# A change to a kernel

A Trainium2 kernel in raw Bass. Each change is traced through the code before it is run; then its result is given, and at the end why.

## The inputs

From the reference program:

~~~python
kernel_name = 'mk_vit_tower_d2_tok_img256_r4_1a9884'
~~~

The reference program's inputs, by name, type and shape:

~~~text
x: float32 [128, 128, 64, 3]
L0_tok_ln0_g: float32 [192]
L0_tok_ln0_b: float32 [192]
L0_tok_ln1_g: float32 [128]
L0_tok_ln1_b: float32 [128]
L0_tok_conv1_w: float32 [128, 128, 5, 3]
L0_tok_conv1_b: float32 [128]
L0_tok_conv2_w: float32 [128, 128, 5, 2]
L0_tok_conv2_b: float32 [128]
L0_tok_conv3_w: float32 [256, 128, 5, 2]
L0_tok_conv3_b: float32 [256]
L0_tok_out_w: float32 [128, 64]
L0_tok_out_b: float32 [64]
L0_attn_conv_w: float32 [64, 64, 5]
L0_attn_conv_b: float32 [64]
L0_attn_sqrt_beta: float32 [1, 1, 64]
L0_attn_ln_w: float32 [64]
L0_attn_ln_b: float32 [64]
L0_attn_q_w: float32 [64, 64]
L0_attn_q_b: float32 [64]
L0_attn_k_w: float32 [64, 64]
L0_attn_k_b: float32 [64]
L0_attn_v_w: float32 [64, 64]
L0_attn_v_b: float32 [64]
L0_attn_out_w: float32 [64, 64]
L0_attn_out_b: float32 [64]
L0_attn_gammas: float32 [8, 1, 1]
L0_ffn_router_w: float32 [8, 64]
L0_ffn_w1: float32 [8, 64, 64]
L0_ffn_b1: float32 [8, 64]
L0_ffn_w2: float32 [8, 64, 64]
L0_ffn_b2: float32 [8, 64]
L1_attn_W_Q: float32 [256, 64]
L1_attn_W_K: float32 [64, 64]
L1_attn_W_V: float32 [64, 64]
L1_attn_wq: float32 [4, 64]
L1_attn_wk: float32 [64]
L1_attn_wv: float32 [64]
L1_attn_Wg0: float32 [64, 128]
L1_attn_bg0: float32 [64]
L1_attn_Wg1: float32 [64, 128]
L1_attn_bg1: float32 [64]
L1_attn_Wout: float32 [64, 128]
L1_attn_bout: float32 [64]
L1_ffn_route_id: int32 [64]
L1_ffn_Wi: float32 [128, 64]
L1_ffn_bi: float32 [128]
L1_ffn_Wr: float32 [2, 16, 128, 128]
L1_ffn_br: float32 [2, 16, 128]
L1_ffn_Ws: float32 [2, 1, 128, 128]
L1_ffn_bs: float32 [2, 1, 128]
L1_ffn_Wo: float32 [64, 128]
L1_ffn_bo: float32 [64]
~~~

## The kernel

This version passes the check below. Parts that the changes do not touch are left out, as marked.

~~~python
from contextlib import ExitStack
import concourse.bass as bass
import numpy as np
from concourse import mybir
F32 = mybir.dt.float32
BF16 = mybir.dt.bfloat16
I32 = mybir.dt.int32
ALU = mybir.AluOpType
ACT = mybir.ActivationFunctionType
AX_X = mybir.AxisListType.X
B, T, J, D = 128, 128, 64, 64
PAIRS = B // 2
HALF = T // 2
H0, DK = 8, 8
SL, SH = H0 * HALF, H0 * T
SA = SL + SH
NEXP = 8
NH1, C1, WIN, ROT = 4, 64, 16, 16
QB = 32
NBLK = 2 * T // QB
KW = QB + WIN
HID, NRT = 128, 16
EPS = 1e-5
def after(eng, sem, count):
    if isinstance(count, int) and count <= 0:
        return
    eng.wait_ge(sem, count)
def after_all(eng, carrier, *waits):
    for sem, n in waits:
        after(eng, sem, n)
    if any(not isinstance(n, int) for _, n in waits):
        carrier()
def each_pair(eng, depth, body, unroll=2):
    peel = max(unroll, -(-depth // unroll) * unroll)
    for t in range(peel):
        body(t, t % unroll, lambda d, t=t: 0 <= t - d)
    with eng.Fori(peel, PAIRS - unroll + 1, unroll) as i:
        for k in range(unroll):
            body(i + k if k else i, k, lambda d: True)
    for t in range(PAIRS, PAIRS + depth):
        body(t, t % unroll, lambda d, t=t: t - d < PAIRS)
def last(count):
    return min(count, PAIRS) if isinstance(count, int) else count
def tower(nc, a, out):
    ctx = ExitStack()
    with ctx:
        def sb(name, shape, dt=F32, c=ctx):
            return c.enter_context(nc.sbuf_tensor(name, shape, dt))
        stage_sems = []
        def sem(name):
            stage_sems.append(nc.alloc_semaphore(name))
            return stage_sems[-1]
        def end_stage():
            nc.clear_and_free_semaphores(list(stage_sems))
            stage_sems.clear()
            nc.all_engine_barrier()
        psum = ctx.enter_context(nc.psum_tensor("psum", [128, 8, 512], F32))
        h_all = sb("h_all", [128, PAIRS, 2, D])
        ident = sb("ident", [128, 128])
        setup = sem("setup")
        st = Stage(nc, a, out, sb, sem, psum, h_all, ident)
        with nc.Block() as block:
            @block.sync
            def _(sp):
                sp.dma_start(ident[:], a["c_ident"]).then_inc(setup, 16)
                sp.wait_ge(setup, 16)
# ... lines 67 to 83 stand in the diff
        self.psum, self.h_all, self.ident = psum, h_all, ident
def token_stage(st, c):
    nc, a, psum, h_all, ident = st.nc, st.a, st.psum, st.h_all, st.ident
    def sb(n, s, dt=F32):
        return st.sb(n, s, dt, c)
    def sem(n):
        return st.sem(n)
    w1 = sb("w1", [128, 15, 128])
    w2 = sb("w2", [128, 10, 128])
# ... lines 93 to 95 left out
    ln1 = sb("ln1", [128, 2, 2, J])
# ... lines 97 to 114 left out
    scrap = sb("scrap_t", [128, 1])
    stats = sb("stats_t", [128, 8, 6])
    mv = sb("mv_t", [128, 8, 2])
    lnv = sb("lnv_t", [128, 8])
    rstd = sb("rstd_t", [128, 8])
    p1, p2, p3, pT, pO = (psum[:, k] for k in range(5))
# ... lines 121 to 123 left out
    loaded, zeroed = sem("tok_loaded"), sem("tok_zeroed")
    folded, bias_mm = sem("tok_folded"), sem("tok_bias_mm")
    x_loaded = [sem("x_loaded0"), sem("x_loaded1")]
# ... lines 127 to 130 left out
    res_turned, resT_ready, projected, h_written = sem("res_turned"), sem("resT_ready"), sem("projected"), sem("h_written")
    consts = [(w1[:], a["w1"]), (w2[:], a["w2"]), (w3[:], a["w3"]), (bias[:], a["conv_bias"]),
# ... lines 133 to 137 left out
        def _(sp):
            for dst, src in consts:
                sp.dma_start(dst, src).then_inc(loaded, 16)
            def body(t, par, live):
                if live(0) and not (isinstance(t, int) and t >= PAIRS):
                    after(sp, scaled, t - 1)
                    sp.dma_start(xin[:, par], a["x"][bass.ds(2 * t, 2)].rearrange("g t k -> t g k")).then_inc(x_loaded[par], 16)
            each_pair(sp, 0, body)
        @block.gpsimd
        def _(pool):
            for buf in (cin1, cin2, cin3):
                pool.memset(buf[:], 0.0).then_inc(zeroed, 1)
            pool.memset(mv[:], 1.0).then_inc(zeroed, 1)
            pool.memset(ones[:], 1.0).then_inc(zeroed, 1)
# ... lines 152 to 297 left out
def distance_attention_stage(st, c):
    nc, a, psum, h_all, ident = st.nc, st.a, st.psum, st.h_all, st.ident
    def sb(n, s, dt=F32):
        return st.sb("at_" + n, s, dt, c)
    def sem(n):
        return st.sem("at_" + n)
# ... lines 304 to 315 left out
    hcur = sb("hcur", [128, 2, D])
    xh = sb("xh", [128, 2, 128])
    xT = sb("xT", [65, 2, 4 + T])
    hidn = sb("hidn", [128, 2, 128])
    hT = sb("hT", [65, 2, T])
    QT = sb("QT", [128, 2, 2 * T])
    KT = sb("KT", [128, 2, 4, 2 * T])
    V9 = sb("V9", [128, 4, 2, H0, DK + 1])
    VL = sb("VL", [128, 4, H0 // 2, 2, 2 * (DK + 1)])
    P = sb("P", [128, SA])
    E = sb("E", [128, 2, SA])
    R = sb("R", [128, SA + 1])
    mx = sb("mx", [128, 2, 16])
    rT = sb("rT", [128, 16])
    PTL, PTH = sb("PTL", [128, H0 // 2, 128]), sb("PTH", [128, H0, 128])
# ... lines 331 to 333 left out
    scrap = sb("scrap", [128, 1])
    stats, mv, lnv, rstd = sb("stats", [128, 4, 6]), sb("mv", [128, 4, 2]), sb("lnv", [128, 4]), sb("rstd", [128, 4])
    S2 = [psum[:, 3 * p:3 * p + 3].rearrange("p b n -> p (b n)") for p in range(2)]
    X, Y = psum[:, 6], psum[:, 7]
    O = Y[:, 0:288].rearrange("p (n g e) -> p n g e", g=2, e=DK + 1)
# ... lines 339 to 344 left out
    consts = [(convw[:], a["a_conv"]), (beta[:], a["a_beta"].partition_broadcast(65)), (wraw[:], a["a_w"]), (lnw[:], a["a_lnw"]),
              (lnb_sel[:], a["a_lnb"]), (wo[:], a["a_wo"]), (gam[:], a["a_gam"].partition_broadcast(128)), (posg[:], a["c_pos"]),
              (cont[:], a["c_cont"].partition_broadcast(128)), (E[:, 0, 0:512], a["c_maskl"]), (E[:, 0, 512:1024], a["c_maskh"]),
              (rowm[:], a["c_rowm"])]
    def parts(ap):
        return (ap[:, 0:SL].rearrange("p (h k) -> p h k", h=H0), ap[:, SL:SA].rearrange("p (h k) -> p h k", h=H0))
    def spread(col, k):
        return col.unsqueeze(2).to_broadcast([128, H0, k])
    with nc.Block() as block:
        @block.sync
        def _(sp):
            for dst, src in consts:
                sp.dma_start(dst, src).then_inc(loaded, 16)
        @block.gpsimd
        def _(pool):
            pool.memset(xT[:], 0.0).then_inc(zeroed, 1)
            pool.wait_ge(zeroed, 1)
            for k, (buf, v) in enumerate(((xT[64:65], 1.0), (hT[64:65], 1.0), (aT[64:65], 1.0), (KT[:], 0.0), (V9[:], 1.0), (VL[:], 0.0),
                                          (R[:, SA:SA + 1], 0.0), (mv[:], 1.0), (xh[:], 0.0), (hidn[:], 0.0), (att[:], 0.0),
                                          (VL[0:64].rearrange("p r h s e -> p (r h) s e")[:, :, 0], 1.0),
                                          (VL[64:128].rearrange("p r h s e -> p (r h) s e")[:, :, 1], 1.0))):
                pool.memset(buf, v).then_inc(zeroed, 1)
                pool.wait_ge(zeroed, k + 2)
        @block.vector
        def _(dve):
            def carry():
                dve.tensor_copy(scrap[:], ident[:, 0:1])
            dve.wait_ge(loaded, 16 * len(consts))
# ... lines 373 to 398 left out
            def body(t, par, live):
                p0, p1 = par % 2, 1 - par % 2
                def to(d):
                    return last(t + 1 - d if d < 1 else t - (d - 1) if d > 1 else t)
                if live(0):
                    dve.tensor_copy(hcur[:], h_all[:, bass.ds(t, 1)].rearrange("p u s d -> p (u s) d")).then_inc(s["h_copied"], 1)
# ... lines 405 to 407 left out
                    i.then_inc(s["stats1"], 1)
                    after_all(dve, carry, (s["stats1"], to(0)))
                    for k in range(2):
                        i = dve.bn_aggr(mv[:, k], stats[:, k])
                    i.then_inc(s["var1"], 1)
                    after(dve, s["rstd1"], to(0))
# ... lines 414 to 419 stand in the diff
                        r = slice(64 * g, 64 * g + 64)
                        i = dve.reciprocal(rs[r], O[r, :, g, DK])
                    i.then_inc(s["recip2"], 1)
                    after(dve, s["recip2"], to(5))
                    dve.tensor_tensor(rs[:], rs[:], rowm[:], ALU.mult).then_inc(s["rs_ready"], 1)
                    after(dve, s["rs_ready"], to(5))
                    for g in range(2):
                        r = slice(64 * g, 64 * g + 64)
# ... lines 428 to 477 stand in the diff
                        i = dve.reciprocal(rT[:, 8 * k:8 * k + 8], ap[:, :, 0])
                    i.then_inc(s["recip1"], 1)
                    dve.tensor_tensor(E[:, p0], R[:, 1:SA + 1], posg[:], ALU.mult).then_inc(s["dist1"], 1)
                    after(dve, s["recip1"], to(2))
                    after(dve, s["dist1"], to(2))
# ... lines 483 to 488 stand in the diff
            act.preload_act_table_set("natural_log_exp_and_others")
            act.wait_ge(loaded, 16 * len(consts))
# ... lines 491 to 493 left out
            act.activation(gtmp[:], gtmp[:], ACT.Exp, scale=-1.0).then_inc(g_step, 1)
            act.wait_ge(g_step, 2)
            act.activation(gtmp[:], gtmp[:], ACT.Ln, bias=1.0).then_inc(g_step, 1)
            def turned(t, r):
                after(act, s["pt_turned"], (t - 4) * 3 + r + 1)
                if r == 0:
                    after(act, s["pv_done"], t - 4)
                    act.activation(PTL[:].rearrange("p h n -> p (h n)"), Y, ACT.Copy).then_inc(s["pt_ready"], 1)
                else:
                    act.activation(PTH[:, 4 * r - 4:4 * r].rearrange("p h n -> p (h n)"), Y, ACT.Copy).then_inc(s["pt_ready"], 1)
            def body(t, par, live):
                p0, p1 = par % 2, 1 - par % 2
                def to(d):
                    return last(t + 1 - d if d < 1 else t - (d - 1) if d > 1 else t)
                if live(3):
                    after(act, s["d_ready"], to(3))
                    act.activation(E[:, p1], E[:, p1], ACT.Ln).then_inc(s["ln_d"], 1)
                if live(0):
                    after(act, s["var1"], to(0))
                    act.activation(lnv[:, 0:2], mv[:, 0:2, 1], ACT.Ln, bias=EPS).then_inc(s["ln1"], 1)
                if live(0):
                    after(act, s["ln1"], to(0))
                    act.activation(rstd[:, 0:2], lnv[:, 0:2], ACT.Exp, scale=-0.5).then_inc(s["rstd1"], 1)
                if live(3):
                    after(act, s["ln_d"], to(3))
                    act.activation(E[:, p1], E[:, p1], ACT.Exp, scale=0.5).then_inc(s["exp_d"], 1)
                if live(3):
                    after(act, s["exp_d"], to(3))
                    act.activation(E[:, p1], E[:, p1], ACT.Exp, scale=-1.0).then_inc(s["eff_ready"], 1)
                if live(1):
# ... lines 524 to 555 stand in the diff
                    ins.then_inc(s["k_ready"], 1)
                    after(act, s["v_done"], to(1))
                    act.activation(V9[:, (par - 1) % 4, :, :, 0:DK], S2[p1][:, 1024:1152].rearrange("p (g h e) -> p g h e", g=2, h=H0), ACT.Copy)
                    for u in range(2):
                        r = slice(64 * u, 64 * u + 64)
# ... lines 561 to 566 stand in the diff
                    act.activation(P[:], E[:, p1], ACT.Exp).then_inc(s["p_ready"], 1)
            each_pair(act, 5, body, 4)
        @block.tensor
        def _(pe):
            pe.wait_ge(loaded, 16 * len(consts))
            pe.wait_ge(zeroed, 14)
            pe.matmul(X[0:65, 0:512], lnb_sel[:], wraw[0:64, 0:512], start=True, stop=True)
            pe.matmul(Y[0:65, 0:64], lnb_sel[:], wraw[0:64, 512:576], start=True, stop=True).then_inc(fold_mm, 1)
            pe.wait_ge(fold, 16)
            def turn(t, r):
                if r == 0:
                    after(pe, s["p_ready"], t - 3)
                    after(pe, s["q_ready"], last(t - 1))
                    after(pe, s["att_ready"], t - 4)
                else:
                    after(pe, s["pt_ready"], (t - 4) * 3 + r)
                for n in range(4):
                    i = pe.transpose(Y[:, 128 * n:128 * n + 128], P[:, 512 * r + 128 * n:512 * r + 128 * n + 128], ident[:])
                i.then_inc(s["pt_turned"], 1)
            def body(t, par, live):
                p0, p1 = par % 2, 1 - par % 2
                def to(d):
                    return last(t + 1 - d if d < 1 else t - (d - 1) if d > 1 else t)
                if live(1):
                    after(pe, s["hid_ready"], to(1))
                    after(pe, s["h_written"], to(6))
# ... lines 593 to 608 stand in the diff
                        for g in range(2):
                            for tap in range(5):
                                i = pe.matmul(X[64 * g:64 * g + 64, 64 * k:64 * k + 64], xT[:, g, HALF * k + tap:HALF * k + tap + HALF],
# ... lines 612 to 618 stand in the diff
                    hTf = hT[:].rearrange("p g n -> p (g n)")
# ... lines 620 to 630 stand in the diff
                    after(pe, s["h_written"], to(6))
                    for k in range(2):
                        i = pe.transpose(X[:, 128 * k:128 * k + 128], att[:, k], ident[:])
                    i.then_inc(s["a_turned"], 1)
                if live(1):
                    after(pe, s["pt_ready"], 3 * to(4))
                    after(pe, s["q_ready"], to(2))
                    for k in range(2):
                        i = pe.matmul(Y[:, 256 * k:256 * k + 256], waug[:, 128 * k:128 * k + 128], hTf, start=True, stop=True)
                    i.then_inc(s["q_done"], 1)
                if live(5):
                    after(pe, s["aT_ready"], to(5))
# ... lines 643 to 658 stand in the diff
                    pe.matmul(S[:, 0:512], identb[:], maskl[:], start=True, stop=False, skip_group_check=True)
                    for b in (1, 2):
                        pe.matmul(S[:, 512 * b:512 * b + 512], identb[:], maskh[:], start=True, stop=False, skip_group_check=True)
                    for h in range(H0):
                        for k, base, n in ((0, HALF * h, HALF), (1, SL + T * h, T)):
                            for g in range(2):
# ... lines 665 to 670 stand in the diff
    def sb(n, s, dt=F32):
        return st.sb("moe_" + n, s, dt, c)
    def sem(n):
        return st.sem("moe_" + n)
    NP = NEXP // 2
# ... lines 676 to 696 stand in the diff
            for dst, src in consts:
                sp.dma_start(dst, src).then_inc(loaded, 16)
# ... lines 699 to 830 stand in the diff
        return st.sb("wa_" + n, s, dt, c)
    def sem(n):
        return st.sem("wa_" + n)
# ... lines 834 to 842 left out
    hcur, x, xT = sb("hcur", [128, 2, D]), sb("x", [128, 2, 128]), sb("xT", [D, 2 * T])
# ... lines 844 to 847 left out
    QT, KT = sb("QT", [C1, NBLK, NH1, QB]), sb("KT", [C1, 2, WIN + T])
    mx, P0 = sb("mx", [128, NBLK]), sb("P0", [128, NBLK, KW])
# ... lines 850 to 852 left out
    stats, mv, lnv, rstd = sb("stats", [128, 2, 6]), sb("mv", [128, 2, 2]), sb("lnv", [128, 2]), sb("rstd", [128, 2])
    scrap = sb("scrap", [128, 1])
    p0, pQ, p3, pP, pO = psum[:, 0], psum[:, 1:3], psum[:, 3], psum[:, 4:6], psum[:, 6:8]
# ... lines 856 to 859 left out
    s = {n: sem(n) for n in names}
    loaded, zeroed, fold, fold_mm = sem("loaded"), sem("zeroed"), sem("fold"), sem("fold_mm")
    consts = [(wqkv[:], a["w_qkv"]), (wn[:], a["w_norm"].partition_broadcast(128)), (cosq[:], a["c_cosq"]), (sinq[:], a["c_sinq"]),
              (coso[:], a["c_coso"]), (sino[:], a["c_sino"]), (sq[:, 0], a["c_maskw"]),
              (wg[:], a["w_g"]), (wo4[:], a["w_o"]), (mrow[:], a["w_bout"])]
    with nc.Block() as block:
        @block.sync
        def _(sp):
            for dst, src in consts:
                sp.dma_start(dst, src).then_inc(loaded, 16)
        @block.gpsimd
        def _(pool):
            for k, (buf, v) in enumerate(((x[:], 0.0), (qkv[:, :, :, W:W + 1], 1.0), (KT[:], 0.0), (PZ[:], 0.0), (os[:], 0.0), (OT[64:65], 1.0))):
                pool.memset(buf, v).then_inc(zeroed, 1)
                pool.wait_ge(zeroed, k + 1)
        @block.vector
        def _(dve):
            def carry():
# ... lines 878 to 890 left out
                def to(d):
                    return last(t + 1 - d if d < 1 else t - (d - 1) if d > 1 else t)
# ... lines 893 to 895 left out
                    dve.tensor_copy(hcur[:], h_all[:, bass.ds(t, 1)].rearrange("p u s d -> p (u s) d")).then_inc(s["h_copied"], 1)
# ... lines 897 to 937 left out
                    dve.tensor_reduce(mx[:], sc, AX_X, ALU.max).then_inc(s["max_done"], 1)
# ... lines 939 to 961 left out
                    dve.tensor_tensor(hv, p0[:, 0:128].rearrange("p (s d) -> p s d", s=2), hv, ALU.add).then_inc(s["h_written"], 1)
# ... lines 963 to 978 left out
                def to(d):
                    return last(t + 1 - d if d < 1 else t - (d - 1) if d > 1 else t)
# ... lines 981 to 1038 left out
            def turn(t, rounds):
                for r in rounds:
                    for m in range(4 * r, min(4 * r + 4, 10)):
                        i = pe.transpose(pP[:, r % 2, 128 * (m % 4):128 * (m % 4) + 128], PZ[:, m // 2].rearrange("p g n -> p (g n)")[:, 128 * (m % 2):128 * (m % 2) + 128], ident[:])
                    i.then_inc(s["p_turned"], 1)
            def body(t, par, live):
                def to(d):
                    return last(t + 1 - d if d < 1 else t - (d - 1) if d > 1 else t)
# ... lines 1047 to 1112 left out
    nc, a, psum, h_all, ident, out = st.nc, st.a, st.psum, st.h_all, st.ident, st.out
    def sb(n, s, dt=F32):
        return st.sb("rf_" + n, s, dt, c)
    def sem(n):
        return st.sem("rf_" + n)
# ... lines 1118 to 1122 left out
    hcur, x, xT = sb("hcur", [128, 2, D]), sb("x", [128, 2, 128]), sb("xT", [D, 2 * T])
    H1, H2, H3 = sb("H1", [HID, 2, 2 * T]), sb("H2", [HID, 2 * T]), sb("H3", [HID, 2 * T])
    fin = sb("fin", [128, 2, 2, D])
    stats, mv, lnv, rstd = sb("stats", [128, 2, 6]), sb("mv", [128, 2, 2]), sb("lnv", [128, 2]), sb("rstd", [128, 2])
    scrap = sb("scrap", [128, 1])
    pX, pA, pB, pC, pO = (psum[:, k] for k in range(5))
# ... lines 1129 to 1133 left out
    consts = [(wi[:], a["r_wi"]), (ws[:], a["r_ws"]), (wo[:], a["r_wo"]), (bi[:], a["r_bi"]), (bo[:], a["r_bo"]), (eye[:], a["c_eye"]), (ri[:], a["r_route"])]
# ... lines 1135 to 1187 left out
                    dve.tensor_copy(hcur[:], h_all[:, bass.ds(t, 1)].rearrange("p u s d -> p (u s) d")).then_inc(s["h_copied"], 1)
# ... lines 1189 to 1262 left out
def _host_constants(i):
# ... lines 1264 to 1304 left out
    w1 = np.zeros((128, NEXP // 2, 128), np.float32)
    w2 = np.zeros((128, NEXP // 2, D), np.float32)
    sel = np.zeros((128, NEXP // 2, 128), np.float32)
# ... lines 1308 to 1313 left out
    b2 = np.zeros((128, D), np.float32)
    b2[96:96 + NEXP] = f["L0_ffn_b2"]
    router = np.zeros((128, NEXP), np.float32)
# ... lines 1317 to 1319 left out
    tok = np.zeros((128, 2, 128), np.float32)
# ... lines 1321 to 1328 left out
    to = (p % QB)[:, None] + (64 * (n // 4) + QB * (n % 2))[None]
# ... lines 1330 to 1353 left out
    r["c_eye"] = eye
    r["r_wi"], r["r_bi"] = f["L1_ffn_Wi"].T, f["L1_ffn_bi"][:, None]
    r["r_wo"], r["r_bo"] = f["L1_ffn_Wo"].T, f["L1_ffn_bo"][None]
# ... lines 1357 to 1362 stand in the diff
    from concourse import mybir as _mybir
    from concourse.bass_utils import run_bass_kernel_spmd as _run
    nc = _bacc.Bacc("TRN2", target_bir_lowering=False, num_devices=1)
    host = _host_constants(inputs)
    arrays, args = {}, {}
# ... lines 1368 to 1373 stand in the diff
    return r.results[0]["out_0_dram"]
~~~

## The check

Each version is built for the chip and then run in the instruction-level simulator with its race detector on. The run must end, and the outputs must be finite and agree with the reference within bounds. A version can fail by a data race, a semaphore race, a deadlock, NaN or inf, wrong values, a read of memory that it has not written, or a refusal by the build. The simulator fills memory that was never written with NaN and refuses most reads of bytes that still belong to an earlier tile.

## Change 1, to the kernel above

~~~diff
--- before.py
+++ after.py
@@ -67,17 +67,30 @@
         with ExitStack() as c:
             token_stage(st, c)
         end_stage()
-        with ExitStack() as c:
-            distance_attention_stage(st, c)
-        end_stage()
-        with ExitStack() as c:
-            mixture_stage(st, c)
-        end_stage()
-        with ExitStack() as c:
-            window_attention_stage(st, c)
-        end_stage()
-        with ExitStack() as c:
-            routed_stage(st, c)
+        if a["stop"] >= 2:
+            with ExitStack() as c:
+                distance_attention_stage(st, c)
+            end_stage()
+        if a["stop"] >= 3:
+            with ExitStack() as c:
+                mixture_stage(st, c)
+            end_stage()
+        if a["stop"] >= 4:
+            with ExitStack() as c:
+                window_attention_stage(st, c)
+            end_stage()
+        if a["stop"] >= 5:
+            with ExitStack() as c:
+                routed_stage(st, c)
+        if a["stop"] < 5:
+            dbg = sem("dbg")
+            with nc.Block() as block:
+                @block.sync
+                def _(sp):
+                    for u in range(PAIRS):
+                        for g in range(2):
+                            sp.dma_start(out[2 * u + g].rearrange("(s t) d -> t s d", s=2), h_all[64 * g:64 * g + 64, u]).then_inc(dbg, 16)
+                    sp.wait_ge(dbg, 16 * 128)
 class Stage:
     def __init__(self, nc, a, out, sb, sem, psum, h_all, ident):
         self.nc, self.a, self.out, self.sb, self.sem = nc, a, out, sb, sem
@@ -414,6 +427,19 @@
                     for k in range(2):
                         i = dve.tensor_scalar(xh[:, k, 0:D], hcur[:, k], mv[:, k, 0:1], rstd[:, k:k + 1], ALU.subtract, ALU.mult)
                     i.then_inc(s["x_ready"], 1)
+                if live(2):
+                    after(dve, s["s_done"], to(2))
+                    for k, ap in enumerate(parts(S2[p0])):
+                        i = dve.tensor_reduce(mx[:, 0, 8 * k:8 * k + 8], ap, AX_X, ALU.max)
+                    i.then_inc(s["max1"], 1)
+                    after(dve, s["max1"], to(2))
+                    after(dve, s["p_ready"], to(4))
+                    for k, (ap, e, n) in enumerate(zip(parts(S2[p0]), parts(E[:, p0]), (HALF, T))):
+                        i = dve.tensor_tensor(e, ap, spread(mx[:, 0, 8 * k:8 * k + 8], n), ALU.subtract)
+                    i.then_inc(s["x1_ready"], 1)
+                if live(3):
+                    after(dve, s["eff_ready"], to(3))
+                    dve.scalar_tensor_tensor(out=E[:, p1], in0=E[:, p1], scalar=1e-5, in1=S2[p1], op0=ALU.max, op1=ALU.mult).then_inc(s["s2_done"], 1)
                 if live(5):
                     after(dve, s["pv_done"], to(5))
                     for g in range(2):
@@ -428,50 +454,33 @@
                         i = dve.tensor_tensor(att[r, :, 0:D].rearrange("p s (h e) -> p s h e", h=H0), O[r, :, g, 0:DK].rearrange("p (s h) e -> p s h e", s=2),
                                               rs[r].rearrange("p (s h) -> p s h", s=2).unsqueeze(3).to_broadcast([64, 2, H0, DK]), ALU.mult)
                     i.then_inc(s["att_ready"], 1)
-                if live(2):
-                    after(dve, s["s_done"], to(2))
-                    for k, ap in enumerate(parts(S2[p0])):
-                        i = dve.tensor_reduce(mx[:, 0, 8 * k:8 * k + 8], ap, AX_X, ALU.max)
-                    i.then_inc(s["max1"], 1)
-                    after(dve, s["max1"], to(2))
-                    after(dve, s["p_ready"], to(4))
-                    for k, (ap, e, n) in enumerate(zip(parts(S2[p0]), parts(E[:, p0]), (HALF, T))):
-                        i = dve.tensor_tensor(e, ap, spread(mx[:, 0, 8 * k:8 * k + 8], n), ALU.subtract)
-                    i.then_inc(s["x1_ready"], 1)
-                if live(3):
-                    after(dve, s["eff_ready"], to(3))
-                    dve.scalar_tensor_tensor(out=E[:, p1], in0=E[:, p1], scalar=1e-5, in1=S2[p1], op0=ALU.max, op1=ALU.mult).then_inc(s["s2_done"], 1)
-                if live(0):
-                    after(dve, s["conv_done"], to(0))
-                    for k in range(2):
-                        i = dve.bn_stats(stats[:, 2 + k], X[:, 64 * k:64 * k + 64])
-                    i.then_inc(s["stats2"], 1)
-                    after_all(dve, carry, (s["stats2"], to(0)))
-                    for k in range(2):
-                        i = dve.bn_aggr(mv[:, 2 + k], stats[:, 2 + k])
-                    i.then_inc(s["var2"], 1)
                 if live(3):
                     after(dve, s["s2_done"], to(3))
                     for k, e in enumerate(parts(E[:, p1])):
                         i = dve.tensor_reduce(mx[:, 1, 8 * k:8 * k + 8], e, AX_X, ALU.max)
                     i.then_inc(s["max2"], 1)
                 if live(0):
-                    after(dve, s["rstd2"], to(0))
-                    for k in range(2):
-                        i = dve.tensor_scalar(hidn[:, k, 0:D], X[:, 64 * k:64 * k + 64], mv[:, 2 + k, 0:1], rstd[:, 2 + k:3 + k], ALU.subtract, ALU.mult)
-                    i.then_inc(s["hid_ready"], 1)
+                    after(dve, s["conv_done"], to(0))
+                    for k in range(2):
+                        i = dve.bn_stats(stats[:, 2 + k], X[:, 64 * k:64 * k + 64])
+                    i.then_inc(s["stats2"], 1)
+                    after_all(dve, carry, (s["stats2"], to(0)))
+                    for k in range(2):
+                        i = dve.bn_aggr(mv[:, 2 + k], stats[:, 2 + k])
+                    i.then_inc(s["var2"], 1)
                 if live(3):
                     after(dve, s["max2"], to(3))
                     for k, (e, n) in enumerate(zip(parts(E[:, p1]), (HALF, T))):
                         i = dve.tensor_tensor(e, e, spread(mx[:, 1, 8 * k:8 * k + 8], n), ALU.subtract)
                     i.then_inc(s["x2_ready"], 1)
+                if live(0):
+                    after(dve, s["rstd2"], to(0))
+                    for k in range(2):
+                        i = dve.tensor_scalar(hidn[:, k, 0:D], X[:, 64 * k:64 * k + 64], mv[:, 2 + k, 0:1], rstd[:, 2 + k:3 + k], ALU.subtract, ALU.mult)
+                    i.then_inc(s["hid_ready"], 1)
                 if live(2):
                     after(dve, s["e1_ready"], to(2))
                     dve.tensor_tensor_scan(R[:, 0:SA][:, ::-1], cont[:, ::-1], E[:, p0, ::-1], 0.0, ALU.mult, ALU.add).then_inc(s["scan_done"], 1)
-                if live(5):
-                    after(dve, s["out_done"], to(5))
-                    hv = h_all[:, bass.ds(t - 5, 1)].rearrange("p u s d -> p (u s) d")
-                    dve.tensor_tensor(hv, X[:, 0:128].rearrange("p (s d) -> p s d", s=2), hv, ALU.add).then_inc(s["h_written"], 1)
                 if live(2):
                     after(dve, s["scan_done"], to(2))
                     for k, ap in enumerate(parts(R)):
@@ -483,6 +492,10 @@
                     for k, (e, n) in enumerate(zip(parts(E[:, p0]), (HALF, T))):
                         i = dve.scalar_tensor_tensor(out=e, in0=e, scalar=1e-16, in1=spread(rT[:, 8 * k:8 * k + 8], n), op0=ALU.max, op1=ALU.mult)
                     i.then_inc(s["d_ready"], 1)
+                if live(5):
+                    after(dve, s["out_done"], to(5))
+                    hv = h_all[:, bass.ds(t - 5, 1)].rearrange("p u s d -> p (u s) d")
+                    dve.tensor_tensor(hv, X[:, 0:128].rearrange("p (s d) -> p s d", s=2), hv, ALU.add).then_inc(s["h_written"], 1)
             each_pair(dve, 5, body, 4)
         @block.scalar
         def _(act):
@@ -524,32 +537,30 @@
                     after(act, s["hid_turned"], to(1))
                     act.activation(hT[0:64].rearrange("p g (s t) -> p s g t", s=2),
                                    X[0:64, 0:256].rearrange("p (s g t) -> p s g t", s=2, g=2), ACT.Copy).then_inc(s["hT_ready"], 1)
-                if live(4):
-                    turned(t, 0)
                 if live(0):
                     after(act, s["x_turned"], to(0))
                     act.activation(xT[0:64, :, 4:4 + T].rearrange("p g (s t) -> p s g t", s=2),
                                    X[0:64, 0:256].rearrange("p (s g t) -> p s g t", s=2, g=2), ACT.Copy).then_inc(s["xT_ready"], 1)
-                if live(4):
-                    turned(t, 1)
                 if live(2):
                     after(act, s["x1_ready"], to(2))
                     act.activation(E[:, p0], E[:, p0], ACT.Exp).then_inc(s["e1_ready"], 1)
                 if live(4):
-                    turned(t, 2)
+                    turned(t, 0)
                 if live(0):
                     after(act, s["var2"], to(0))
                     act.activation(lnv[:, 2:4], mv[:, 2:4, 1], ACT.Ln, bias=1e-12).then_inc(s["ln2"], 1)
                     after(act, s["ln2"], to(0))
                     act.activation(rstd[:, 2:4], lnv[:, 2:4], ACT.Exp, scale=-0.5).then_inc(s["rstd2"], 1)
+                if live(4):
+                    turned(t, 1)
+                if live(4):
+                    turned(t, 2)
                 if live(5):
                     after(act, s["a_turned"], to(5))
                     act.activation(aT[0:64].rearrange("p s n -> p (s n)"), X[0:64, 0:256], ACT.Copy).then_inc(s["aT_ready"], 1)
                 if live(1):
-                    after(act, s["q_done"], to(1))
+                    after(act, s["k_done"], to(1))
                     after(act, s["s_done"], to(2))
-                    act.activation(QT[:].rearrange("p s n -> p (s n)"), Y, ACT.Copy).then_inc(s["q_ready"], 1)
-                    after(act, s["k_done"], to(1))
                     for i in range(4):
                         r = slice(32 * i, 32 * i + 32)
                         ins = act.activation(KT[r, :, i], S2[p1][r, 512:1024].rearrange("p (s n) -> p s n", s=2), ACT.Copy)
@@ -561,6 +572,10 @@
                         ins = act.activation(VL[r, (par - 1) % 4, :, u].rearrange("p h (g e) -> p g h e", g=2)[:, :, :, 0:DK],
                                              S2[p1][r, 1024 + 128 * u:1152 + 128 * u].rearrange("p (g h e) -> p g h e", g=2, h=H0)[:, :, u::2], ACT.Copy)
                     ins.then_inc(s["v_ready"], 1)
+                if live(1):
+                    after(act, s["q_done"], to(1))
+                    after(act, s["s_done"], to(2))
+                    act.activation(QT[:].rearrange("p s n -> p (s n)"), Y, ACT.Copy).then_inc(s["q_ready"], 1)
                 if live(3):
                     after(act, s["x2_ready"], to(3))
                     after(act, s["pt_turned"], (t - 3) * 3)
@@ -593,16 +608,12 @@
                     for k in range(2):
                         i = pe.transpose(X[:, 128 * k:128 * k + 128], hidn[:, k], ident[:])
                     i.then_inc(s["hid_turned"], 1)
-                if live(4):
-                    turn(t, 0)
                 if live(0):
                     after(pe, s["x_ready"], to(0))
                     after(pe, s["hT_ready"], to(1))
                     for k in range(2):
                         i = pe.transpose(X[:, 128 * k:128 * k + 128], xh[:, k], ident[:])
                     i.then_inc(s["x_turned"], 1)
-                if live(4):
-                    turn(t, 1)
                 if live(0):
                     after(pe, s["xT_ready"], to(0))
                     for k in range(2):
@@ -612,7 +623,7 @@
                                               convw[:, tap], start=tap == 0, stop=tap == 4)
                     i.then_inc(s["conv_done"], 1)
                 if live(4):
-                    turn(t, 2)
+                    turn(t, 0)
                 if live(1):
                     after(pe, s["hT_ready"], to(1))
                     after(pe, s["s2_done"], to(3))
@@ -620,11 +631,16 @@
                     for k in range(2):
                         i = pe.matmul(S2[p1][:, 512 + 256 * k:768 + 256 * k], waug[:, 256 + 128 * k:384 + 128 * k], hTf, start=True, stop=True)
                     i.then_inc(s["k_done"], 1)
+                if live(4):
+                    turn(t, 1)
+                if live(1):
                     for g in range(2):
                         i = pe.matmul(S2[p1][:, 1024 + 64 * g:1088 + 64 * g], hT[:, g], waug[:, 512:576], start=True, stop=True)
                     for g in range(2):
                         i = pe.matmul(S2[p1][64:128, 1152 + 64 * g:1216 + 64 * g], hT[:, g, 0:HALF], waug[:, 512:576], start=True, stop=True)
                     i.then_inc(s["v_done"], 1)
+                if live(4):
+                    turn(t, 2)
                 if live(5):
                     after(pe, s["hid_ready"], to(0))
                     after(pe, s["att_ready"], to(5))
@@ -643,16 +659,8 @@
                     for k in range(2):
                         i = pe.matmul(X[:, 64 * k:64 * k + 64], aT[:, k], wo[:], start=True, stop=True)
                     i.then_inc(s["out_done"], 1)
-                if live(4):
-                    after(pe, s["pt_ready"], 3 * to(4))
+                if live(1):
                     after(pe, s["q_ready"], to(1))
-                    v = V9[:, par]
-                    for h in range(0, H0, 2):
-                        pe.matmul(O[:, h:h + 2].rearrange("p h g e -> p (h g e)"), PTL[:, h // 2], VL[:, par, h // 2].rearrange("p s e -> p (s e)"), start=True, stop=True)
-                    for h in range(H0):
-                        i = pe.matmul(O[:, H0 + h].rearrange("p g e -> p (g e)"), PTH[:, h], v[:, :, h], start=True, stop=True)
-                    i.then_inc(s["pv_done"], 1)
-                if live(1):
                     after(pe, s["v_ready"], to(1))
                     after(pe, s["s2_done"], to(3))
                     S = S2[p1]
@@ -665,6 +673,15 @@
                                 i = pe.matmul(S[64 * g:64 * g + 64, base:base + n], QT[:, h // 4, T * g + HALF * k:T * g + HALF * k + HALF],
                                               KT[:, h // 4, h % 4, T * g:T * g + n], start=False, stop=True, skip_group_check=True)
                     i.then_inc(s["s_done"], 1)
+                if live(4):
+                    after(pe, s["pt_ready"], 3 * to(4))
+                    after(pe, s["q_ready"], to(1))
+                    v = V9[:, par]
+                    for h in range(0, H0, 2):
+                        pe.matmul(O[:, h:h + 2].rearrange("p h g e -> p (h g e)"), PTL[:, h // 2], VL[:, par, h // 2].rearrange("p s e -> p (s e)"), start=True, stop=True)
+                    for h in range(H0):
+                        i = pe.matmul(O[:, H0 + h].rearrange("p g e -> p (g e)"), PTH[:, h], v[:, :, h], start=True, stop=True)
+                    i.then_inc(s["pv_done"], 1)
             each_pair(pe, 5, body, 4)
 def mixture_stage(st, c):
     nc, a, psum, h_all, ident = st.nc, st.a, st.psum, st.h_all, st.ident
@@ -676,21 +693,22 @@
     w1, sel, w2 = sb("w1", [128, NP, 128]), sb("sel", [128, NP, 128]), sb("w2", [128, NP, D])
     b2, router, iota = sb("b2", [128, D]), sb("router", [128, NEXP]), sb("iota", [128, 2, NEXP])
     hcur, hnew = sb("hcur", [128, 2, D]), sb("hnew", [128, 2, D])
-    tok = sb("tok", [128, 2, 128])
+    tok = sb("tok", [128, 4, 2, 128])
     tokT, xT = sb("tokT", [128, 2, 2 * T]), sb("xT", [128, 2 * T])
     lg, m8, i8, fi = sb("lg", [128, 2, NEXP]), sb("m8", [128, 2, 8]), sb("i8", [128, 2, 8], mybir.dt.uint32), sb("fi", [128, 2, 8])
     d12, e12, w12 = sb("d12", [128, 2]), sb("e12", [128, 2]), sb("w12", [128, 2, 2])
     den = sb("den", [128, 2])
     eq = sb("eq", [128, 2, 2, NEXP])
-    G = sb("G", [128, NP, 2 * T])
+    G = sb("G", [128, 2, NP, 2 * T])
     stats, mv, lnv, rstd = sb("stats", [128, 2, 6]), sb("mv", [128, 2, 2]), sb("lnv", [128, 2]), sb("rstd", [128, 2])
-    scrap = sb("scrap", [128, 1])
+    scrap = sb("scrap", [128, 4])
+    column = [0]
     pX, pW, pH, pC, pY = psum[:, 0], psum[:, 1], psum[:, 2:4], psum[:, 4:6], psum[:, 6]
     names = """h_copied stats1 var1 ln1 rstd1 t_ready t_turned xT_ready logits lg_ready max_done idx_done fi_done d_done e_done
                lg_ready2 den_done w1_done w2_done eq_done c_done w_turned tokT_ready up_done gelu_done cb_done g_ready down_done h_written x_added""".split()
     s = {n: sem(n) for n in names}
     loaded, zeroed = sem("loaded"), sem("zeroed")
-    consts = [(w1[:], a["m_w1"]), (sel[:], a["c_sel"]), (w2[:], a["m_w2"]), (b2[:], a["m_b2"]), (router[:], a["m_router"]), (iota[:], a["c_iota"]), (tok[:], a["c_tok"])]
+    consts = [(w1[:], a["m_w1"]), (sel[:], a["c_sel"]), (w2[:], a["m_w2"]), (b2[:], a["m_b2"]), (router[:], a["m_router"]), (iota[:], a["c_iota"]), *[(tok[:, r], a["c_tok"]) for r in range(4)]]
     with nc.Block() as block:
         @block.sync
         def _(sp):
@@ -699,132 +717,156 @@
         @block.vector
         def _(dve):
             def carry():
-                dve.tensor_copy(scrap[:], ident[:, 0:1])
+                column[0] = (column[0] + 1) % 4
+                dve.tensor_copy(scrap[:, column[0]:column[0] + 1], ident[:, 0:1])
             dve.wait_ge(loaded, 16 * len(consts))
             def body(t, par, live):
-                q = 1 - par
-                if live(0):
+                def to(d):
+                    return last(t + 1 - d if d < 1 else t - (d - 1) if d > 1 else t)
+                x = tok[:, par]
+                if live(0):
+                    after(dve, s["t_ready"], to(1))
+                    after(dve, s["x_added"], to(1))
                     dve.tensor_copy(hcur[:], h_all[:, bass.ds(t, 1)].rearrange("p u s d -> p (u s) d")).then_inc(s["h_copied"], 1)
-                    after(dve, s["h_copied"], t + 1)
+                if live(3):
+                    after(dve, s["gelu_done"], to(3))
+                    after(dve, s["cb_done"], to(3))
+                    for k in range(2):
+                        g = G[:, (par - 3) % 2, 2 * k:2 * k + 2].rearrange("p e n -> p (e n)")
+                        i = dve.tensor_tensor(g, g, pC[:, k], ALU.mult)
+                    i.then_inc(s["g_ready"], 1)
+                if live(0):
+                    after(dve, s["h_copied"], to(0))
                     for k in range(2):
                         i = dve.bn_stats(stats[:, k], hcur[:, k])
                     i.then_inc(s["stats1"], 1)
-                    after_all(dve, carry, (s["stats1"], t + 1))
+                if live(1):
+                    after(dve, s["logits"], to(1))
+                    dve.tensor_copy(lg[:].rearrange("p k e -> p (k e)"), pX[:, 0:16]).then_inc(s["lg_ready"], 1)
+                if live(0):
+                    after_all(dve, carry, (s["stats1"], to(0)))
                     for k in range(2):
                         i = dve.bn_aggr(mv[:, k], stats[:, k])
                     i.then_inc(s["var1"], 1)
                 if live(1):
-                    after(dve, s["gelu_done"], t)
-                    after(dve, s["cb_done"], t)
-                    for k in range(2):
-                        g = G[:, 2 * k:2 * k + 2].rearrange("p e n -> p (e n)")
-                        i = dve.tensor_tensor(g, g, pC[:, k], ALU.mult)
-                    i.then_inc(s["g_ready"], 1)
-                if live(0):
-                    after(dve, s["rstd1"], t + 1)
-                    for k in range(2):
-                        i = dve.tensor_scalar(tok[:, k, 0:D], hcur[:, k], mv[:, k, 0:1], rstd[:, k:k + 1], ALU.subtract, ALU.mult)
-                    i.then_inc(s["t_ready"], 1)
-                    after(dve, s["t_ready"], t + 1)
-                    dve.tensor_tensor(h_all[:, bass.ds(t, 1)].rearrange("p u s d -> p (u s) d"), hcur[:], tok[:, :, 0:D], ALU.add)\
-                       .then_inc(s["x_added"], 1)
-                    after(dve, s["logits"], t + 1)
-                    dve.tensor_copy(lg[:].rearrange("p k e -> p (k e)"), pX[:, 0:16]).then_inc(s["lg_ready"], 1)
-                    after_all(dve, carry, (s["lg_ready"], t + 1))
+                    after_all(dve, carry, (s["lg_ready"], to(1)))
                     for k in range(2):
                         i = dve.max(m8[:, k], lg[:, k])
                     i.then_inc(s["max_done"], 1)
-                    after_all(dve, carry, (s["max_done"], t + 1))
+                    after_all(dve, carry, (s["max_done"], to(1)))
+                    dve.tensor_tensor(d12[:], m8[:, :, 1], m8[:, :, 0], ALU.subtract).then_inc(s["d_done"], 1)
                     for k in range(2):
                         i = dve.max_index(i8[:, k], m8[:, k], lg[:, k])
                     i.then_inc(s["idx_done"], 1)
-                    dve.tensor_tensor(d12[:], m8[:, :, 1], m8[:, :, 0], ALU.subtract).then_inc(s["d_done"], 1)
-                    after(dve, s["idx_done"], t + 1)
+                if live(0):
+                    after(dve, s["rstd1"], to(0))
+                    for k in range(2):
+                        i = dve.tensor_scalar(x[:, k, 0:D], hcur[:, k], mv[:, k, 0:1], rstd[:, k:k + 1], ALU.subtract, ALU.mult)
+                    i.then_inc(s["t_ready"], 1)
+                if live(1):
+                    after(dve, s["idx_done"], to(1))
                     dve.tensor_copy(fi[:], i8[:]).then_inc(s["fi_done"], 1)
-                    after(dve, s["fi_done"], t + 1)
+                    after(dve, s["e_done"], to(1))
+                    dve.tensor_scalar(den[:], e12[:], 1.0, None, ALU.add).then_inc(s["den_done"], 1)
+                    after(dve, s["fi_done"], to(1))
                     for n in range(2):
                         i = dve.tensor_tensor(eq[:, n], iota[:], fi[:, :, n:n + 1].to_broadcast([128, 2, NEXP]), ALU.is_equal)
                     i.then_inc(s["eq_done"], 1)
-                    after(dve, s["e_done"], t + 1)
-                    dve.tensor_scalar(den[:], e12[:], 1.0, None, ALU.add).then_inc(s["den_done"], 1)
-                    after(dve, s["den_done"], t + 1)
+                    after(dve, s["den_done"], to(1))
                     dve.reciprocal(w12[:, 0], den[:]).then_inc(s["w1_done"], 1)
-                    after(dve, s["w1_done"], t + 1)
+                if live(0):
+                    after(dve, s["t_ready"], to(0))
+                    dve.tensor_tensor(h_all[:, bass.ds(t, 1)].rearrange("p u s d -> p (u s) d"), hcur[:], x[:, :, 0:D], ALU.add)\
+                       .then_inc(s["x_added"], 1)
+                if live(1):
+                    after(dve, s["w1_done"], to(1))
                     dve.tensor_tensor(w12[:, 1], w12[:, 0], e12[:], ALU.mult).then_inc(s["w2_done"], 1)
-                    after(dve, s["w2_done"], t + 1)
-                    after(dve, s["eq_done"], t + 1)
+                    after(dve, s["w2_done"], to(1))
+                    after(dve, s["eq_done"], to(1))
                     for n in range(2):
                         i = dve.tensor_tensor(eq[:, n], eq[:, n], w12[:, n].unsqueeze(2).to_broadcast([128, 2, NEXP]), ALU.mult)
                     i.then_inc(s["c_done"], 1)
-                    after(dve, s["c_done"], t + 1)
-                    dve.tensor_tensor(tok[:, :, 96:96 + NEXP], eq[:, 0], eq[:, 1], ALU.add).then_inc(s["lg_ready2"], 1)
-                if live(1):
-                    after(dve, s["down_done"], t)
-                    hv = h_all[:, bass.ds(t - 1, 1)].rearrange("p u s d -> p (u s) d")
+                if live(3):
+                    after(dve, s["down_done"], to(3))
+                    hv = h_all[:, bass.ds(t - 3, 1)].rearrange("p u s d -> p (u s) d")
                     dve.tensor_tensor(hv, pY[:, 0:128].rearrange("p (s d) -> p s d", s=2), hv, ALU.add).then_inc(s["h_written"], 1)
-            each_pair(dve, 1, body)
+                if live(1):
+                    after(dve, s["c_done"], to(1))
+                    dve.tensor_tensor(tok[:, (par - 1) % 4, :, 96:96 + NEXP], eq[:, 0], eq[:, 1], ALU.add).then_inc(s["lg_ready2"], 1)
+            each_pair(dve, 3, body, 4)
         @block.scalar
         def _(act):
             act.wait_ge(loaded, 16 * len(consts))
             def body(t, par, live):
-                q = 1 - par
-                if live(0):
+                def to(d):
+                    return last(t + 1 - d if d < 1 else t - (d - 1) if d > 1 else t)
+                if live(0) or live(1):
                     act.preload_act_table_set("natural_log_exp_and_others")
-                    after(act, s["var1"], t + 1)
+                if live(0):
+                    after(act, s["var1"], to(0))
                     act.activation(lnv[:], mv[:, :, 1], ACT.Ln, bias=EPS).then_inc(s["ln1"], 1)
-                    after(act, s["ln1"], t + 1)
+                    after(act, s["ln1"], to(0))
                     act.activation(rstd[:], lnv[:], ACT.Exp, scale=-0.5).then_inc(s["rstd1"], 1)
-                    after(act, s["t_turned"], t + 1)
+                if live(1):
+                    after(act, s["d_done"], to(1))
+                    act.activation(e12[:], d12[:], ACT.Exp).then_inc(s["e_done"], 1)
+                if live(2):
+                    after(act, s["w_turned"], to(2))
+                    act.activation(tokT[:, par % 2], pW[:, 0:256], ACT.Copy).then_inc(s["tokT_ready"], 1)
+                if live(0):
+                    after(act, s["t_turned"], to(0))
                     act.activation(xT[:], pX[:, 0:256], ACT.Copy).then_inc(s["xT_ready"], 1)
-                    after(act, s["d_done"], t + 1)
-                    act.activation(e12[:], d12[:], ACT.Exp).then_inc(s["e_done"], 1)
-                    after(act, s["w_turned"], t + 1)
-                    act.activation(tokT[:, par], pW[:, 0:256], ACT.Copy).then_inc(s["tokT_ready"], 1)
-                    after(act, s["up_done"], t + 1)
-                    after(act, s["down_done"], t)
-                    for k in range(2):
-                        i = act.activation(G[:, 2 * k:2 * k + 2].rearrange("p e n -> p (e n)"), pH[:, k], ACT.Gelu)
+                if live(2):
+                    after(act, s["up_done"], to(2))
+                    after(act, s["down_done"], to(4))
+                    for k in range(2):
+                        i = act.activation(G[:, par % 2, 2 * k:2 * k + 2].rearrange("p e n -> p (e n)"), pH[:, k], ACT.Gelu)
                     i.then_inc(s["gelu_done"], 1)
-            each_pair(act, 1, body)
+            each_pair(act, 3, body, 4)
         @block.tensor
         def _(pe):
             pe.wait_ge(loaded, 16 * len(consts))
             def body(t, par, live):
-                q = 1 - par
-                if live(0):
-                    after(pe, s["t_ready"], t + 1)
-                    after(pe, s["lg_ready"], t)
-                    for k in range(2):
-                        i = pe.transpose(pX[:, 128 * k:128 * k + 128], tok[:, k], ident[:])
+                def to(d):
+                    return last(t + 1 - d if d < 1 else t - (d - 1) if d > 1 else t)
+                if live(2):
+                    after(pe, s["lg_ready2"], to(2))
+                    after(pe, s["tokT_ready"], to(3))
+                    for k in range(2):
+                        i = pe.transpose(pW[:, 128 * k:128 * k + 128], tok[:, (par - 2) % 4, k], ident[:])
+                    i.then_inc(s["w_turned"], 1)
+                if live(2):
+                    after(pe, s["tokT_ready"], to(2))
+                    after(pe, s["gelu_done"], to(3))
+                    for e in range(NP):
+                        i = pe.matmul(pH[:, e // 2, 256 * (e % 2):256 * (e % 2) + 256], w1[:, e], tokT[:, par % 2], start=True, stop=True)
+                    i.then_inc(s["up_done"], 1)
+                if live(0):
+                    after(pe, s["t_ready"], to(0))
+                    after(pe, s["lg_ready"], to(1))
+                    for k in range(2):
+                        i = pe.transpose(pX[:, 128 * k:128 * k + 128], tok[:, par, k], ident[:])
                     i.then_inc(s["t_turned"], 1)
-                if live(1):
-                    after(pe, s["g_ready"], t)
-                    after(pe, s["h_written"], t - 1)
+                if live(3):
+                    after(pe, s["g_ready"], to(3))
+                    after(pe, s["h_written"], to(4))
                     for k in range(2):
                         n = slice(128 * k, 128 * k + 128)
-                        pe.matmul(pY[:, 64 * k:64 * k + 64], tokT[:, q, n], b2[:], start=True, stop=False)
+                        pe.matmul(pY[:, 64 * k:64 * k + 64], tokT[:, (par - 3) % 2, n], b2[:], start=True, stop=False)
                         for e in range(NP):
-                            i = pe.matmul(pY[:, 64 * k:64 * k + 64], G[:, e, n], w2[:, e], start=False, stop=e == NP - 1)
+                            i = pe.matmul(pY[:, 64 * k:64 * k + 64], G[:, (par - 3) % 2, e, n], w2[:, e], start=False, stop=e == NP - 1)
                     i.then_inc(s["down_done"], 1)
-                if live(0):
-                    after(pe, s["xT_ready"], t + 1)
+                if live(2):
+                    after(pe, s["g_ready"], to(3))
+                    for e in range(NP):
+                        i = pe.matmul(pC[:, e // 2, 256 * (e % 2):256 * (e % 2) + 256], sel[:, e], tokT[:, par % 2], start=True, stop=True)
+                    i.then_inc(s["cb_done"], 1)
+                if live(0):
+                    after(pe, s["xT_ready"], to(0))
                     for k in range(2):
                         i = pe.matmul(pX[:, 8 * k:8 * k + 8], xT[:, 128 * k:128 * k + 128], router[:], start=True, stop=True)
                     i.then_inc(s["logits"], 1)
-                    after(pe, s["lg_ready2"], t + 1)
-                    after(pe, s["tokT_ready"], t)
-                    for k in range(2):
-                        i = pe.transpose(pW[:, 128 * k:128 * k + 128], tok[:, k], ident[:])
-                    i.then_inc(s["w_turned"], 1)
-                    after(pe, s["tokT_ready"], t + 1)
-                    after(pe, s["gelu_done"], t)
-                    for e in range(NP):
-                        i = pe.matmul(pH[:, e // 2, 256 * (e % 2):256 * (e % 2) + 256], w1[:, e], tokT[:, par], start=True, stop=True)
-                    i.then_inc(s["up_done"], 1)
-                    for e in range(NP):
-                        i = pe.matmul(pC[:, e // 2, 256 * (e % 2):256 * (e % 2) + 256], sel[:, e], tokT[:, par], start=True, stop=True)
-                    i.then_inc(s["cb_done"], 1)
-            each_pair(pe, 1, body)
+            each_pair(pe, 3, body, 4)
 def window_attention_stage(st, c):
     nc, a, psum, h_all, ident = st.nc, st.a, st.psum, st.h_all, st.ident
     def sb(n, s, dt=F32):
@@ -1357,6 +1399,7 @@
     r["r_route"] = f["L1_ffn_route_id"][None]
     r["c_ident"] = np.eye(128, dtype=np.float32)
     return {k: np.ascontiguousarray(v) for k, v in r.items()}
+STOP = 5
 def kernel(**inputs):
     import numpy as _np
     import concourse.bacc as _bacc
@@ -1368,6 +1411,7 @@
     for name, v in host.items():
         arrays[f"in_{name}_dram"] = v
         args[name] = nc.dram_tensor(f"in_{name}_dram", v.shape, _mybir.dt.from_np(v.dtype), kind="ExternalInput").ap()
+    args["stop"] = STOP
     out = nc.dram_tensor("out_0_dram", (B, T, D), F32, kind="ExternalOutput").ap()
     tower(nc, args, out)
     r = _run(nc, [arrays], core_ids=[0])
~~~

### Trace

1. The hunks in order.
 - `tower`: stages 2 to 5 sit behind `a["stop"]`, with a debug store when it is below 5.
 - Attention VectorE: the `s_done`/`s2_done` blocks move ahead of the `pv_done` block. conv statistics, hidden normalisation and `h_written` move later.
 - Attention ScalarE: `turned` rounds are spread out, and K/V copies precede the QT copy.
 - Attention TensorE: `turn` rounds move, v is split from k, and scores precede pv.
 - Mixture: depth 1 becomes 3, unroll 2 becomes 4. `tok` gets 4 slots, `G` 2, `scrap` 4 columns; `consts` has 10 entries; all three bodies are rewritten.
 - `kernel`: `STOP = 5`, `args["stop"] = STOP`.

2. Stop gate. `args["stop"] = STOP` is set before `tower(nc, args, out)`. With 5, every `>=` holds and the `dbg` block is never traced. The emitted stages equal the old ones.

3. Counts. `to(d)` is t+1-d in every case, capped at 64, so `to(d)` waits for pair t-d. With unroll 4, bodies 0..3 are peeled, 4..63 run in the loop, and the tail uses t%4. Slot arithmetic on `par` is therefore arithmetic on t.

4. Attention: does the new order close a cycle? Take body t with t-1 finished.
 - VectorE issues var1(t); ScalarE has d_ready(t-3) from body t-1 and gives rstd1(t) and eff_ready(t-3).
 - TensorE does hid_turned(t-1), x_turned(t) and conv(t), fed by hT_ready and xT_ready, which ScalarE now issues with no `turned` between.
 - VectorE gets s_done(t-2) and p_ready(t-4) from body t-1, then x1_ready, s2_done(t-3), and att_ready(t-5) from pv_done(t-5) of body t-1. Then var2(t).
 - TensorE `turn(t, 0)` needs p_ready(t-4), q_ready(t-2) and att_ready(t-5), all present. ScalarE does e1, `turned(t, 0)`, rstd2(t), then `turned(t, 1)`.
 - TensorE does k (s2_done(t-3) present), turn 1, v, turn 2, then a_turned, which needs hid_ready(t), following rstd2(t).
 - q needs pt_ready ≥ 3(t-3), out needs aT_ready; ScalarE proceeds to k_ready, v_ready, q_ready, p_ready(t-3). Scores and pv follow; VectorE ends with d_ready(t-2), h_written(t-5).
 Every wait is met by an earlier item, so no cycle. In the tail, t=66: p_ready wants pt_turned ≥ 189, that is pairs 0..62, and body 66 turns pair 62.

5. Attention bank 7 (`Y`). Its users in order are turn 0..2, q, pv, then VectorE's read of `O`. q follows `pt_ready` ≥ 3(t-3), pv follows `q_ready` ≥ t, and `turn(t+1, 0)` waits `att_ready` ≥ t-3, which is pair t-4, just read. Bodies before 4 have only q, guarded by `q_ready` to(2). Closed.

6. Attention bank 6 (`X`). hid_turned, x_turned (after hT_ready), conv (after xT_ready), VectorE reads up to hid_ready(t), then a_turned (waits it), out (after aT_ready), and VectorE's `h_written` read. The next hid_turned at t+1 waits `h_written` to(6), pair t-5. Moving `h_written` last keeps this exact.

7. Attention score banks. k(t-1) and v(t-1) write `S2[p1]`, last read by s2_done(t-3), which k waits. Scores wait `v_ready`; ScalarE's K copies stand ahead of it. Was k_ready needed? `v_ready` and `q_ready` both follow the K copies on a strict FIFO queue, so scores see KT. QT is rewritten only after `s_done` to(2). V9's slot for t-1 was read by pv(t-5), and `turned(t, 0)` waited pv_done ≥ t-4.

8. Attention SBUF. hidn is overwritten after conv_done(t), which follows hid_turned(t-1) on TensorE. att(t-5) is written after pv_done(t-5), later in TensorE's order than a_turned(t-6); the Trainium skill's TensorE page says matmuls complete in program order. hT(t-1) waits hid_turned(t-1), after the q, k, v of body t-1. max2 waits s2_done, x2 waits max2, so RAW on E and mx is covered.

9. Mixture cycle test, body t. VectorE needs gelu and cb of t-3 and logits(t-1), all from bodies t-1. Then lg, var1(t), d_done(t-1). ScalarE gives rstd1(t), e_done(t-1). TensorE has lg_ready2(t-2) from body t-1, gives w_turned(t-2); ScalarE gives tokT(t-2); up(t-2) needs gelu(t-3). t_turned(t) needs t_ready(t) and lg_ready(t-1), both earlier than VectorE's down_done wait. down(t-3) needs g_ready(t-3), issued early. So VectorE's `down_done` to(3) is met and lg_ready2(t-1) issues. First trip t=0 has only live(0) items; at t=64, live(0) is off and logits ≥ 64 is pair 63. No cycle.

10. Mixture slots.
 - `tok` slot t%4 is rewritten at body t. Its old reader is w_turned(t-4). VectorE has waited gelu_done ≥ t-2, pair t-3, which implies w_turned(t-3). The weight columns are written at body t+1 after logits of pair t, hence after t_turned(t). All four slots are filled by DMA and waited with 160.
 - `tokT[par % 2]` for t-2 overwrites t-4, last read by down(t-4) in TensorE body t-1; ScalarE waits w_turned(t-2), later in that order.
 - `G[par % 2]` waits down_done ≥ t-3, pair t-4. VectorE and TensorE use (par-3)%2, matching.

11. Mixture banks. pX: t_turned waits lg_ready(t-1), logits wait xT_ready. pW waits tokT_ready(t-3). pH waits gelu_done(t-3). pC waits g_ready(t-3). pY waits h_written(t-4). Each is the last reader.

12. Mixture VectorE to itself: does next `is_equal` overwrite eq while the `lg_ready2` add still reads it? No wait names lg_ready2 there, but body t+1 waits `h_copied` (or, at t=64, lg_ready) of later VectorE work before `is_equal`, and the queue is strict FIFO. Consecutive carries now use different scrap columns, since stats1's and lg_ready's have no wait between them. The e12, d12, den, fi, w12 chains each have their named wait.

13. Activation tables. The preload covers live(0) or live(1), so pair 63's Exp at t=64 is after it; bodies 65 on need only Copy and Gelu. Space grows by 4 KiB for G and 3 KiB for tok, small.

14. Weighing: no step found a missing order, cycle or wrong slot. The riskiest access is the tokT rewrite against down(t-4), closed by `after(act, s["w_turned"], to(2))` with TensorE's program-order completion; next is the eq rewrite. The forecast is a pass.

Verdict before the run: it passes the check (chance of passing: 86 in 100).

### Result

The version passed the check.

## Why change 1 passed

A near version failed with a data race:

~~~text
RaceCondition: Single-core race (core 0)
WRITE(moe_scrap) without proper synchronization with prior op WRITE(moe_scrap) which is DVE instruction #4434, but this WRITE is only synchronized with DVE instructions through #4433.
Prior Instruction I-4547 : DVE TensorCopy wait:S[moe_stats1]>=R[DVE_tmp_4539] out=[dt.float32@moe_scrap_set:[[1, 128], [1, 1]]] in=[dt.float32@ident_set:[[128, 128], [1, 1]]] 
Current Instruction I-4551 : DVE TensorCopy wait:S[moe_lg_ready]>=R[DVE_DVE_each_pair_fori_4519_i_snap_4522] out=[dt.float32@moe_scrap_set:[[1, 128], [1, 1]]] in=[dt.float32@ident_set:[[128, 128], [1, 1]]] 
~~~

From that version to this one (the hunks that bear on the fault; 3 others are left out):

~~~diff
--- before.py
+++ after.py
@@ -702,5 +702,6 @@
     G = sb("G", [128, 2, NP, 2 * T])
     stats, mv, lnv, rstd = sb("stats", [128, 2, 6]), sb("mv", [128, 2, 2]), sb("lnv", [128, 2]), sb("rstd", [128, 2])
-    scrap = sb("scrap", [128, 1])
+    scrap = sb("scrap", [128, 4])
+    column = [0]
     pX, pW, pH, pC, pY = psum[:, 0], psum[:, 1], psum[:, 2:4], psum[:, 4:6], psum[:, 6]
     names = """h_copied stats1 var1 ln1 rstd1 t_ready t_turned xT_ready logits lg_ready max_done idx_done fi_done d_done e_done
@@ -717,5 +718,6 @@
         def _(dve):
             def carry():
-                dve.tensor_copy(scrap[:], ident[:, 0:1])
+                column[0] = (column[0] + 1) % 4
+                dve.tensor_copy(scrap[:, column[0]:column[0] + 1], ident[:, 0:1])
             dve.wait_ge(loaded, 16 * len(consts))
             def body(t, par, live):
~~~

The place most easily broken is the scrap write in `carry()`. Only loop bodies call it, because peeled counts are ints. In the new order each body issues the `lg_ready` copy, then the carry after `stats1`, then the carry after `lg_ready`. The second wait therefore covers VectorE only through that copy, which precedes the first carry.

The near version kept one `scrap` column. Its message names the two TensorCopy writes of `moe_scrap`, I-4547 waiting on `moe_stats1` and I-4551 on `moe_lg_ready`: the earlier is #4434, and the later is synchronized only "through #4433".

`column[0] = (column[0] + 1) % 4` gives neighbouring carries different bytes. A body makes three carries, an iteration twelve, so the columns line up over the back edge. A column returns four carries later, past waits such as `idx_done`, whose increment comes from an instruction after the earlier carry.

The old kernel had one column safely: `after(dve, s["t_ready"], t + 1)` stood between those carries, and its increment came after the first. The deciding rule, that a wait orders only work up to its incrementing instruction, comes from the message. The other reuses, of `tok`, `tokT` and `G`, are closed by their named waits.

On a chip. No chip run of this version is shown, and a pass in the simulator leaves that open.

The trace in hindsight. The forecast was right. Step 12 decided it, naming the two carries and their separate columns.

Step 1 is false in "`turned` rounds are spread out": they move later and closer together, with `turned(t, 1)` and `turned(t, 2)` now back to back.

Step 3 is false where it says "bodies 0..3 are peeled, 4..63 run in the loop": that holds for the mixture's depth 3, but attention has depth 5, so its peel is 8 and its loop runs 8..63.

Step 12 is false in "have no wait between them": the `lg_ready` wait stands between them, but its increment comes from a copy issued before the first carry. Step 12 also never tested a column's return after four carries.

The result settles, for the simulator, the `eq` and `tokT` doubts.

To carry over. When software pipelining reorders VectorE's blocks, check for each pair of writes to the same bytes of a shared dummy tile that between them stands an explicit drain or some wait met, directly or through another engine's waits, by the first write itself or by a VectorE compute instruction issued after it, and that rotated slots line up over the loop's back edge.
